# Placement of the Vector engine's waits on the LayerNorm bias semaphores in the phase 1 statistics

A Trainium2 kernel in raw Bass, reviewed for correctness before it was run.

## The reference

~~~python
import numpy as np
import jax
import jax.numpy as jnp
def _softmax(x, axis=-1):
    return jax.nn.softmax(x, axis=axis)
def _gelu(x):
    return jax.nn.gelu(x, approximate=True)
def _silu(x):
    return jax.nn.silu(x)
def _sigmoid(x):
    return jax.nn.sigmoid(x)
def _layernorm(x, axis=-1, eps=1e-05):
    m = jnp.mean(x, axis=axis, keepdims=True)
    v = jnp.var(x, axis=axis, keepdims=True)
    return (x - m) / jnp.sqrt(v + eps)
def _scatter_add(tgt, idx, src, axis=0):
    return tgt.at[idx].add(src)
def _segment_sum(src, seg, n):
    return jax.ops.segment_sum(src, seg, n)
kernel_name = 'mk_decoder_preln_d1_seqx_r8_fc4bb7'
def setup_inputs(seed: int=0):
    np.random.seed(seed)
    _w = jnp.asarray
    def _rec_inputs():
        import jax
        import jax.numpy as jnp
        _rk = jax.random.key(seed)
        x = 0.0002417 + 0.9998 * jax.random.normal(jax.random.fold_in(_rk, 1), (32, 128, 128), jnp.float32)
        _lenS = 128 - jax.random.randint(jax.random.fold_in(_rk, 7), (32,), 0, max(1, 128 // 4) + 1, jnp.int32)
        _lenS2 = 77 - jax.random.randint(jax.random.fold_in(_rk, 8), (32,), 0, max(1, 77 // 4) + 1, jnp.int32)
        _ctx_1024P = jax.random.normal(jax.random.fold_in(_rk, 11), (32, 16, 128), jnp.float32)
        _ctx_1024c = jax.random.dirichlet(jax.random.fold_in(_rk, 511), 0.3 * jnp.ones((16,), jnp.float32), (32, 77))
        _ctx_1024t = jnp.einsum('bsk,bkd->bsd', _ctx_1024c, _ctx_1024P)
        _ctx_1024t = _ctx_1024t * jax.lax.rsqrt(jnp.mean(jnp.square(_ctx_1024t)) + 1e-12) * 0.953939
        ctx_1024 = 7.22013e-05 + 1.00017 * (_ctx_1024t + 0.3 * jax.random.normal(jax.random.fold_in(_rk, 611), (32, 77, 128), jnp.float32))
        return (x, ctx_1024)
    x, ctx_1024 = _rec_inputs()
    def _L0_attn_setup():
        import jax, jax.numpy as jnp
        import numpy as np
        FEATS = 128
        HEAD = 16
        HEAD_DIM = FEATS // HEAD
        EPS = 1e-12
        def _l2norm(t):
            n = jnp.sqrt(jnp.sum(t * t, axis=-1, keepdims=True))
            return t / jnp.maximum(n, EPS)
        key = jax.random.key(seed)
        ks = jax.random.split(key, 10)
        s = 0.02
        inp = {'x': jax.random.normal(ks[0], (4, 256, FEATS), dtype=jnp.float32), 'Wq': jax.random.normal(ks[1], (FEATS, FEATS), dtype=jnp.float32) * s, 'bq': jnp.zeros((FEATS,), dtype=jnp.float32), 'Wk': jax.random.normal(ks[2], (FEATS, FEATS), dtype=jnp.float32) * s, 'bk': jnp.zeros((FEATS,), dtype=jnp.float32), 'Wv': jax.random.normal(ks[3], (FEATS, FEATS), dtype=jnp.float32) * s, 'bv': jnp.zeros((FEATS,), dtype=jnp.float32), 'Wo': jax.random.normal(ks[4], (FEATS, FEATS), dtype=jnp.float32) * s, 'bo': jnp.zeros((FEATS,), dtype=jnp.float32), 'm': jnp.full((HEAD,), 0.5, dtype=jnp.float32)}
        return inp
    _L0_attn_all = _L0_attn_setup()
    _L0_attn_in = {k: v for k, v in _L0_attn_all.items() if k in ('Wq', 'bq', 'Wk', 'bk', 'Wv', 'bv', 'Wo', 'bo', 'm')}
    del _L0_attn_all
    def _L0_xattn_setup():
        import jax, jax.numpy as jnp
        import numpy as np
        EMBED = 128
        HEADS = 16
        HEAD_DIM = EMBED // HEADS
        EXP_DIM = 2 * HEAD_DIM
        def _feature_map(x, fm_w, fm_b):
            z = jnp.einsum('nshd,ed->nshe', x, fm_w) + fm_b
            return jnp.concatenate([jnp.exp(z), jnp.exp(-z)], axis=-1)
        key = jax.random.key(seed)
        ks = jax.random.split(key, 7)
        N, S = (4, 256)
        values = jax.random.normal(ks[0], (N, S, EMBED), dtype=jnp.float32)
        keys_ = jax.random.normal(ks[1], (N, S, EMBED), dtype=jnp.float32)
        query = jax.random.normal(ks[2], (N, S, EMBED), dtype=jnp.float32)
        fm_w = jnp.eye(HEAD_DIM, dtype=jnp.float32) + 0.02 * jax.random.normal(ks[3], (HEAD_DIM, HEAD_DIM), dtype=jnp.float32)
        fm_b = 0.02 * jax.random.normal(ks[4], (HEAD_DIM,), dtype=jnp.float32)
        fc_w = jax.random.normal(ks[5], (EMBED, HEADS * EXP_DIM), dtype=jnp.float32) * (1.0 / np.sqrt(HEADS * EXP_DIM))
        fc_b = jnp.zeros((EMBED,), dtype=jnp.float32)
        return {'values': values, 'keys': keys_, 'query': query, 'fm_w': fm_w, 'fm_b': fm_b, 'fc_w': fc_w, 'fc_b': fc_b}
    _L0_xattn_all = _L0_xattn_setup()
    _L0_xattn_in = {k: v for k, v in _L0_xattn_all.items() if k in ('fm_w', 'fm_b', 'fc_w', 'fc_b')}
    del _L0_xattn_all
    def _L0_ffn_setup():
        import jax, jax.numpy as jnp
        import numpy as np
        B, S, H = (2, 256, 128)
        N, F, SF, K = (16, 128, 512, 1)
        key = jax.random.key(seed)
        ks = jax.random.split(key, 7)
        std = 0.02
        return {'hidden_states': jax.random.normal(ks[0], (B, S, H), dtype=jnp.float32), 'router_w': jax.random.normal(ks[1], (N, H), dtype=jnp.float32) * std, 'gate_up_proj': jax.random.normal(ks[2], (N, H, 2 * F), dtype=jnp.float32) * std, 'down_proj': jax.random.normal(ks[3], (N, F, H), dtype=jnp.float32) * std, 'shared_gate_w': jax.random.normal(ks[4], (SF, H), dtype=jnp.float32) * std, 'shared_up_w': jax.random.normal(ks[5], (SF, H), dtype=jnp.float32) * std, 'shared_down_w': jax.random.normal(ks[6], (H, SF), dtype=jnp.float32) * std}
    _L0_ffn_all = _L0_ffn_setup()
    _L0_ffn_in = {k: v for k, v in _L0_ffn_all.items() if k in ('router_w', 'gate_up_proj', 'down_proj', 'shared_gate_w', 'shared_up_w', 'shared_down_w')}
    del _L0_ffn_all
    return {'x': x, 'ctx_1024': ctx_1024, 'L0_attn_Wq': _L0_attn_in['Wq'], 'L0_attn_bq': _L0_attn_in['bq'], 'L0_attn_Wk': _L0_attn_in['Wk'], 'L0_attn_bk': _L0_attn_in['bk'], 'L0_attn_Wv': _L0_attn_in['Wv'], 'L0_attn_bv': _L0_attn_in['bv'], 'L0_attn_Wo': _L0_attn_in['Wo'], 'L0_attn_bo': _L0_attn_in['bo'], 'L0_attn_m': _L0_attn_in['m'], 'L0_xattn_fm_w': _L0_xattn_in['fm_w'], 'L0_xattn_fm_b': _L0_xattn_in['fm_b'], 'L0_xattn_fc_w': _L0_xattn_in['fc_w'], 'L0_xattn_fc_b': _L0_xattn_in['fc_b'], 'L0_ffn_router_w': _L0_ffn_in['router_w'], 'L0_ffn_gate_up_proj': _L0_ffn_in['gate_up_proj'], 'L0_ffn_down_proj': _L0_ffn_in['down_proj'], 'L0_ffn_shared_gate_w': _L0_ffn_in['shared_gate_w'], 'L0_ffn_shared_up_w': _L0_ffn_in['shared_up_w'], 'L0_ffn_shared_down_w': _L0_ffn_in['shared_down_w']}
def reference(x, ctx_1024, L0_attn_Wq, L0_attn_bq, L0_attn_Wk, L0_attn_bk, L0_attn_Wv, L0_attn_bv, L0_attn_Wo, L0_attn_bo, L0_attn_m, L0_xattn_fm_w, L0_xattn_fm_b, L0_xattn_fc_w, L0_xattn_fc_b, L0_ffn_router_w, L0_ffn_gate_up_proj, L0_ffn_down_proj, L0_ffn_shared_gate_w, L0_ffn_shared_up_w, L0_ffn_shared_down_w):
    import jax
    import jax.numpy as jnp
    def _L0_attn_ref(x, Wq, bq, Wk, bk, Wv, bv, Wo, bo, m):
        import jax, jax.numpy as jnp
        import numpy as np
        FEATS = 128
        HEAD = 16
        HEAD_DIM = FEATS // HEAD
        EPS = 1e-12
        def _l2norm(t):
            n = jnp.sqrt(jnp.sum(t * t, axis=-1, keepdims=True))
            return t / jnp.maximum(n, EPS)
        b, n, f = x.shape
        def proj(W, bias):
            y = x @ W + bias
            return y.reshape(b, n, HEAD, HEAD_DIM).transpose(0, 2, 1, 3)
        q = _l2norm(proj(Wq, bq))
        k = _l2norm(proj(Wk, bk))
        v = proj(Wv, bv)
        sim = jnp.einsum('bhid,bhjd->bhij', q, k)
        sigma_m = jax.nn.sigmoid(m).reshape(1, HEAD, 1, 1)
        scaling = jnp.asarray(n, dtype=x.dtype) ** sigma_m
        attn = sim / scaling
        out = jnp.einsum('bhij,bhjd->bhid', attn, v)
        out = out.transpose(0, 2, 1, 3).reshape(b, n, f)
        return out @ Wo + bo
    def _L0_xattn_ref(values, keys, query, fm_w, fm_b, fc_w, fc_b):
        import jax, jax.numpy as jnp
        import numpy as np
        EMBED = 128
        HEADS = 16
        HEAD_DIM = EMBED // HEADS
        EXP_DIM = 2 * HEAD_DIM
        def _feature_map(x, fm_w, fm_b):
            z = jnp.einsum('nshd,ed->nshe', x, fm_w) + fm_b
            return jnp.concatenate([jnp.exp(z), jnp.exp(-z)], axis=-1)
        N, S, _ = query.shape
        v = values.reshape(N, -1, HEADS, HEAD_DIM)
        k = keys.reshape(N, -1, HEADS, HEAD_DIM)
        q = query.reshape(N, -1, HEADS, HEAD_DIM)
        v, k, q = (_feature_map(x, fm_w, fm_b) for x in (v, k, q))
        scores = jnp.einsum('nqhd,nkhd->nhqk', q, k) / jnp.sqrt(jnp.float32(EMBED))
        attn = jax.nn.softmax(scores, axis=-1)
        out = jnp.einsum('nhql,nlhd->nqhd', attn, v)
        out = out.reshape(N, S, HEADS * EXP_DIM)
        return out @ fc_w.T + fc_b
    def _L0_ffn_ref(hidden_states, router_w, gate_up_proj, down_proj, shared_gate_w, shared_up_w, shared_down_w):
        import jax, jax.numpy as jnp
        import numpy as np
        B, S, H = (2, 256, 128)
        N, F, SF, K = (16, 128, 512, 1)
        b, s, h = hidden_states.shape
        hidden = hidden_states.reshape(-1, h)
        t = hidden.shape[0]
        logits = hidden @ router_w.T
        top_vals, top_idx = jax.lax.top_k(logits, K)
        scores = jnp.full_like(logits, -jnp.inf)
        scores = scores.at[jnp.arange(t)[:, None], top_idx].set(top_vals)
        scores = jax.nn.sigmoid(scores.astype(jnp.float32)).astype(hidden.dtype)
        routed_in = hidden[None, :, :] * scores.T[:, :, None]
        gate_up = jnp.einsum('nth,nhf->ntf', routed_in, gate_up_proj)
        gate, up = jnp.split(gate_up, 2, axis=-1)
        routed_out = jnp.einsum('ntf,nfh->nth', up * jax.nn.silu(gate), down_proj)
        expert_sum = routed_out.sum(axis=0)
        shared = jax.nn.silu(hidden @ shared_gate_w.T) * (hidden @ shared_up_w.T) @ shared_down_w.T
        return (shared + expert_sum).reshape(b, s, h)
    x = x + _L0_attn_ref(_layernorm(x, axis=-1), L0_attn_Wq, L0_attn_bq, L0_attn_Wk, L0_attn_bk, L0_attn_Wv, L0_attn_bv, L0_attn_Wo, L0_attn_bo, L0_attn_m)
    x = x + _L0_xattn_ref(ctx_1024, ctx_1024, _layernorm(x, axis=-1), L0_xattn_fm_w, L0_xattn_fm_b, L0_xattn_fc_w, L0_xattn_fc_b)
    x = x + _L0_ffn_ref(_layernorm(x, axis=-1), L0_ffn_router_w, L0_ffn_gate_up_proj, L0_ffn_down_proj, L0_ffn_shared_gate_w, L0_ffn_shared_up_w, L0_ffn_shared_down_w)
    return x
_drawn_inputs = setup_inputs
def setup_inputs(seed=0):
    import zlib
    import numpy as np
    out = dict(_drawn_inputs(seed))
    spreads = {'L0_attn_bq': (0.0, 0.742),
     'L0_attn_bk': (0.0, 0.4),
     'L0_attn_bv': (0.0, 0.411),
     'L0_attn_bo': (0.0, 0.1),
     'L0_attn_m': (0.5, 0.6),
     'L0_xattn_fc_b': (0.0, 0.8)}
    factors = {'L0_attn_Wk': 3.65,
     'L0_attn_Wv': 4.106,
     'L0_ffn_router_w': 8.0,
     'L0_ffn_gate_up_proj': 8.0,
     'L0_ffn_down_proj': 8.0,
     'L0_ffn_shared_gate_w': 8.0,
     'L0_ffn_shared_up_w': 8.0,
     'L0_ffn_shared_down_w': 8.0}
    for name, (base, spread) in spreads.items():
        noise = np.random.default_rng([zlib.crc32(name.encode()), seed]).standard_normal(out[name].shape)
        drawn = base * np.exp(spread * noise) if base else spread * noise
        out[name] = jnp.asarray(drawn.astype(out[name].dtype))
    for name, factor in factors.items():
        out[name] = (out[name] * factor).astype(out[name].dtype)
    return out
~~~

## The kernel before

This version passed the check below.

Parts that the change does not touch are left out, as marked.

~~~python
import math
from contextlib import ExitStack
import concourse.bass as bass
from concourse import mybir
ALU = mybir.AluOpType
ACT = mybir.ActivationFunctionType
AX = mybir.AxisListType
F32 = mybir.dt.float32
BF16 = mybir.dt.bfloat16
I32 = mybir.dt.int32
U32 = mybir.dt.uint32
P = 128
HEADS, HD = 16, 8
EX = 2 * HD
HALF = HEADS // 2
LN_EPS, L2_EPS = 1e-5, 1e-12
PARTS = 3
Q_PART = (0, 0, 0, 1, 1, 2)
K_PART = (0, 1, 2, 0, 1, 0)
Q_PART = (0, 0, 0, 1, 1, 2)
K_PART = (0, 1, 2, 0, 1, 0)
ROWS = len(Q_PART) * EX
SHIFT_ROWS = ROWS + PARTS
def decoder_layer(nc, t, out):
    B, S, D = t["x"].shape
    KEYS = t["ctx_1024"].shape[1]
    EXPERTS, _, FF3 = t["expert_w"].shape
    FF = FF3 // 3
    SF = t["shared_gateT"].shape[1]
    CH = SF // P
    TOK = B * S
    JP = 4
    NG = B // JP
    GT = JP * S
    JK = JP * KEYS
    JA = 2
    NA = B // JA
    NBUF = 4
    AHEAD = 4
    RING = 8
    TILES = TOK // P + EXPERTS
    SLOTS = TILES * P
    ROW = D + 4
    assert S == D == P and FF == P and HEADS * HD == D and GT == 512
    SCORE_SCALE = float(D) ** -0.5
    UNITS = ((0, 6), (6, 11), (11, 16))
    with ExitStack() as ctx:
        def sb(name, shape, dt=F32):
            return ctx.enter_context(nc.sbuf_tensor(name, shape, dt))
        def arena(name, size):
            start = nc.sbuf_base
            ctx.enter_context(nc.sbuf_tensor(name, [P, size // 4], F32))
            def phase():
                at = [start]
                def place(n, shape, dt=F32):
                    tile = nc.alloc_sbuf_tensor_at(n, shape, dt, offset=at[0])
                    words = 1
                    for d in shape[1:]:
                        words *= d
                    at[0] += -(-words * mybir.dt.size(dt) // 32) * 32
                    assert at[0] <= start + size, (n, at[0] - start)
                    return tile
                return place
            return phase
        def sem(name):
            return ctx.enter_context(nc.semaphore(name))
        bank = [ctx.enter_context(nc.psum_tensor(f"bank{i}", [P, 512], F32)) for i in range(8)]
        qparts = nc.dram_tensor("qparts", (NG, PARTS, EX, HEADS, GT), BF16).ap()
        kparts = nc.dram_tensor("kparts", (NG, PARTS, EX, HEADS, JK), BF16).ap()
        sorted_in = nc.dram_tensor("sorted_in", (SLOTS, ROW), F32).ap()
        routed = nc.dram_tensor("routed", (TOK + SLOTS, D), F32).ap()
        ident = sb("ident_s", [P, P])
        ident_b = sb("ident_b", [P, P], BF16)
        headmask = sb("headmask_s", [P, P])
        signs = sb("signs_s", [P, 2, P])
        signcol = sb("signcol_s", [P, 1])
        before_f = sb("before_f", [P, P])
        before = sb("before_b", [P, P], BF16)
        ones_b = sb("ones_b", [P, P], BF16)
        expert_no = sb("expert_no", [P, EXPERTS])
        tile_no = sb("tile_no", [P, TILES])
        token_no = sb("token_no", [P, B], I32)
        slot_no = sb("slot_no_s", [P, TILES], I32)
        wqkv = sb("wqkv", [P, 3 * D])
        bqkv = sb("bqkv", [P, 3 * D])
        wo = sb("wo", [P, D])
        bo = sb("bo", [P, D])
        m_col = sb("m_col", [P, 1])
        inv_scale = sb("inv_scale", [P, 4])
        map_w = sb("map_w", [P, 2, P])
        map_b = sb("map_b", [P, 2])
        fcw = sb("fcw", [P, 2, D])
        fcb = sb("fcb", [P, D])
        rw = sb("rw", [P, EXPERTS])
        sg = sb("sg", [P, SF])
        su = sb("su", [P, SF])
        sd = sb("sd", [P, CH, D])
        eps = sb("eps", [P, 1])
        eps_p = sb("eps_p", [P, 1])
        power = sb("power", [P, 1])
        carrier = sb("carrier", [P, 1])
        xs = sb("xs", [P, B, D])
        xT_at = nc.sbuf_base
        xT = sb("xT", [P, TOK])
        vals = sb("vals", [KEYS, B, HEADS, EX + 1])
        stats3 = sb("stats3", [P, B, 6])
        mv = sb("mv", [P, B, 2])
        std = sb("std", [P, B])
        rstd = sb("rstd", [P, B])
        xn = [sb(f"xn{i}", [P, JP, D]) for i in range(2)]
        s = {}
        for n in ("const_in", "weights_in", "fill_set", "filled", "std2m", "map_ready", "esc", "esc_dve",
                  "inv_ready", "stat1", "mean1", "std1", "rstd1", "bias1", "xn1", "xT1p", "xT1", "qkvp", "qkv1",
                  "sq1", "ss1", "nmax1", "rn1", "qkn1", "qTp", "qT1", "kvp", "mt1", "mwp", "mw1", "yp",
                  "xb1", "x1", "stat2", "mean2", "std2", "rstd2", "bias2", "xn2", "xT2p", "xT2", "zqp", "qf", "qhi",
                  "qres", "qmid", "qlo", "ctxTp", "ctxT", "zkp", "kf", "khi", "kres", "kmid", "klo", "vp", "v_ready",
                  "ap", "amax", "mhi", "mres", "mmid", "mlo", "mTp", "mT", "bp", "expd", "avp", "avs",
                  "ones_rows", "ones_in", "std1m", "set", "tavp", "rden", "avn", "t2p", "t2", "fcp", "x2", "stat3", "mean3",
                  "xb2", "std3", "xn3", "h_kept", "hTp", "hT", "lgp", "lgT", "lgtp", "lg", "r_step", "oh", "rankp",
                  "escore", "sc_ready", "pos", "rows", "scat", "etile", "gup", "silu", "act", "downp", "x3", "tTp",
                  "tT", "tgup", "tsilu", "tact", "tyd", "ty", "res_add", "res_out"):
            s[n] = sem(n)
        x_in = [sem(f"x_in{i}") for i in range(2)]
        c_in = [sem(f"c_in{i}") for i in range(2)]
        parts_in = [sem(f"parts_in{k}") for k in range(2)]
        early_in = [sem(f"early_in{i}") for i in range(2)]
        m_in = [sem(f"m_in{i}") for i in range(2)]
        q_sent = [[sem(f"q_sent{par}_{hf}") for hf in range(2)] for par in range(2)]
        k_sent = [[sem(f"k_sent{par}_{hf}") for hf in range(2)] for par in range(2)]
        t_in = [sem(f"t_in{i}") for i in range(RING)]
        t_out = [sem(f"t_out{i}") for i in range(RING)]
        y_in = [sem(f"y_in{i}") for i in range(NG // 2)]
        def seqs(tile, g, n=JP):
            return tile[:, bass.ds(g * n, n)]
        def is_first(g):
            return isinstance(g, int) and g == 0
        def wait_on_copy(v, semaphore, value):
            v.wait_ge(semaphore, value)
            v.tensor_copy(carrier[:], eps[:])
        CONSTS = [(ident, "ident"), (headmask, "headmask"), (signs, "signs"), (signcol, "signcol"),
                  (before_f, "before"), (expert_no, "expert_no"), (tile_no, "tile_no"), (token_no, "token_no"), (slot_no, "slot_no"),
                  (map_w, "fm_wT"), (map_b[:, 0:1], "fm_b"), (m_col, "m_col"),
                  (wqkv[:, 0:D], "L0_attn_Wq"), (wqkv[:, D:2 * D], "L0_attn_Wk"), (wqkv[:, 2 * D:3 * D], "L0_attn_Wv"),
                  (wo, "L0_attn_Wo")]
        ROWS_BCAST = [(bqkv[:, 0:D], "L0_attn_bq"), (bqkv[:, D:2 * D], "L0_attn_bk"),
                      (bqkv[:, 2 * D:3 * D], "L0_attn_bv"), (bo[:], "L0_attn_bo"), (fcb[:], "L0_xattn_fc_b")]
        LATE = [(fcw, "fc_wT"), (rw, "router_wT"), (sg, "shared_gateT"), (su, "shared_upT"), (sd, "shared_downT")]
        def ap_of(a):
            return a if isinstance(a, bass.AP) else a[:]
        def sp_phase0(sp):
            sp.dma_start(xs[:, 0:JP], x_seq(0)).then_inc(x_in[0], 16)
            for dst, name in CONSTS:
                sp.dma_start(ap_of(dst), t[name]).then_inc(s["const_in"], 16)
            for dst, name in ROWS_BCAST:
                sp.dma_start(dst, t[name].rearrange("(o f) -> o f", o=1).broadcast_to([P, D])).then_inc(s["const_in"], 16)
        N_CONST = 16 * (len(CONSTS) + len(ROWS_BCAST))
        def dve_phase0(v):
            v.memset(eps[:], LN_EPS)
            v.memset(ones_b[:], 1.0)
            v.memset(vals[:], 1.0).then_inc(s["set"], 1)
            v.wait_ge(s["const_in"], N_CONST)
            v.tensor_copy(ident_b[:], ident[:])
            v.tensor_copy(before[:], before_f[:])
            v.tensor_tensor(map_w[:], map_w[:], signs[:], ALU.mult).then_inc(s["map_ready"], 1)
            v.tensor_tensor(map_b[:, 1:2], map_b[:, 0:1], signcol[:], ALU.mult).then_inc(s["map_ready"], 1)
            v.wait_ge(s["esc"], 1)
            v.tensor_scalar(inv_scale[:, 1:2], inv_scale[:, 0:1], 1.0, None, ALU.add).then_inc(s["esc_dve"], 1)
            v.wait_ge(s["esc_dve"], 1)
            v.reciprocal(inv_scale[:, 2:3], inv_scale[:, 1:2]).then_inc(s["esc_dve"], 1)
        def act_phase0(a):
            a.wait_ge(s["const_in"], N_CONST)
            a.activation(inv_scale[:, 0:1], m_col[:], ACT.Exp, scale=-1.0).then_inc(s["esc"], 1)
            a.wait_ge(s["esc_dve"], 2)
            a.activation(inv_scale[:, 3:4], inv_scale[:, 2:3], ACT.Exp, scale=-math.log(float(S))).then_inc(s["inv_ready"], 1)
        def x_seq(g):
            return t["x"][bass.ds(g * JP, JP)].rearrange("b p f -> p b f")
        qkv_at = nc.sbuf_base
        qkv = [sb(f"qkv{i}", [P, JP, 3 * D]) for i in range(2)]
        ctx_s = [sb(f"ctx{i}", [KEYS, JP, D]) for i in range(2)]
        early = arena("early", 32768)
        sb1 = early()
        ln_stats = [sb1(f"ln_stats{k}", [P, JP, 6]) for k in range(2)]
        ln_mv = [sb1(f"ln_mv{k}", [P, JP, 2]) for k in range(2)]
        ln_std = [sb1(f"ln_std{k}", [P, JP]) for k in range(2)]
        ln_rstd = [sb1(f"ln_rstd{k}", [P, JP]) for k in range(2)]
        ln_mean = [sb1(f"ln_mean{k}", [P, JP]) for k in range(2)]
        ln_bias = [sb1(f"ln_bias{k}", [P, JP]) for k in range(2)]
        xnT = [sb1(f"xnT{i}", [P, GT]) for i in range(2)]
        sq = sb1("sq", [P, JP, 2 * D])
        ss = sb1("ss", [P, JP * 2 * HEADS])
        nrm = sb1("nrm", [P, JP * 2 * HEADS])
        rn = sb1("rn", [P, JP * 2 * HEADS])
        qT = sb1("qT", [P, GT])
        mt = sb1("mt", [P, GT])
        mw = sb1("mw", [P, GT])
        xn2 = [sb1(f"xn2_{i}", [P, JP, D]) for i in range(2)]
        def sp_phase1(sp):
            sp.dma_start(seqs(xs, 1), x_seq(1)).then_inc(x_in[1], 16)
            with sp.Fori(1, NG // 2) as g2:
                for par in range(2):
                    sp.wait_ge(x_in[par], g2 * 16)
                    sp.dma_start(seqs(xs, g2 * 2 + par), x_seq(g2 * 2 + par)).then_inc(x_in[par], 16)
        def loop1(eng, step):
            def group(g2, k):
                if isinstance(g2, int):
                    g = g2 * 2 + k
                    return (g, g % 2, g // 2) if 0 <= g < NG else None
                return (g2 * 2 + k, k % 2, g2 + k // 2)
            def at(g2, k):
                step(group(g2, k + 3), group(g2, k + 2), group(g2, k + 1), group(g2, k))
            for i in range(-3, 0):
                at(0, i)
            with eng.Fori(0, NG // 2 - 2) as g2:
                at(g2, 0)
                at(g2, 1)
            for i in range(NG - 4, NG):
                at(0, i)
        def x_of(g, j):
            return xs[:, bass.ds(g * JP + j, 1)].rearrange("p o f -> p (o f)")
        def dve_phase1(v):
            def statistics(g, k, stat, mean, bias):
                if not is_first(g):
                    v.wait_ge(s[bias], g)
                for j in range(JP):
                    i = v.bn_stats(ln_stats[k][:, j], x_of(g, j))
                i.then_inc(s[stat], 1)
                wait_on_copy(v, s[stat], g + 1)
                for j in range(JP):
                    i = v.bn_aggr(ln_mv[k][:, j], ln_stats[k][:, j])
                i.then_inc(s[mean], 1)
            def step(first, front, middle, back):
                if first:
                    g, par, g2 = first
                    v.wait_ge(x_in[par], g2 * 16 + 16)
                    statistics(g, 0, "stat1", "mean1", "bias1")
                if middle:
                    g, par, _ = middle
                    v.wait_ge(s["sq1"], g + 1)
                    v.tensor_reduce(ss[:], sq[:].rearrange("p j (h d) -> p (j h) d", d=HD), AX.X, ALU.add).then_inc(s["ss1"], 1)
                    v.wait_ge(s["ss1"], g + 1)
                    if not is_first(g):
                        v.wait_ge(s["rn1"], g)
                    v.tensor_scalar(nrm[:], ss[:], L2_EPS * L2_EPS, None, ALU.max).then_inc(s["nmax1"], 1)
                if back:
                    g, par, _ = back
                    v.wait_ge(s["yp"], g + 1)
                    v.wait_ge(s["xb1"], g + 1)
                    x_g = seqs(xs, g).rearrange("p j f -> p (j f)")
                    v.tensor_tensor(x_g, bank[7][:], x_g, ALU.add).then_inc(s["x1"], 1)
                    wait_on_copy(v, s["x1"], g + 1)
                    statistics(g, 1, "stat2", "mean2", "bias2")
                if front:
                    g, par, _ = front
                    for j in range(JP):
                        v.wait_ge(s["qkvp"], g * JP + (j + 1))
                        v.tensor_tensor(qkv[par][:, j], bank[1 + j][:, 0:3 * D], bqkv[:], ALU.add).then_inc(s["qkv1"], 1)
                if middle:
                    g, par, _ = middle
                    v.wait_ge(s["kvp"], g + 1)
                    v.scalar_tensor_tensor(out=mt[:].rearrange("p (j f) -> p j f", j=JP),
                                           in0=bank[6][:].rearrange("p (j f) -> p j f", j=JP), scalar=inv_scale[:, 3:4],
                                           in1=headmask[:].rearrange("p (o f) -> p o f", o=1).broadcast_to([P, JP, P]),
                                           op0=ALU.mult, op1=ALU.mult).then_inc(s["mt1"], 1)
            v.wait_ge(s["inv_ready"], 1)
            loop1(v, step)
        def act_phase1(a):
            def normalise(g, k, bias_s, dst, done):
                a.wait_ge(s[bias_s], g + 1)
                for j in range(JP):
                    i = a.activation(dst[:, j], x_of(g, j), ACT.Identity, scale=ln_rstd[k][:, j:j + 1], bias=ln_bias[k][:, j:j + 1])
                i.then_inc(s[done], 1)
            def step(first, front, middle, back):
                if middle:
                    g, par, _ = middle
                    a.wait_ge(s["qkv1"], g * JP + JP)
                    a.activation(sq[:], qkv[par][:, :, 0:2 * D], ACT.Square).then_inc(s["sq1"], 1)
                if front:
                    g, par, _ = front
                    a.wait_ge(s["xT1p"], g + 1)
                    a.copy(xnT[par][:], bank[0][:]).then_inc(s["xT1"], 1)
                if first:
                    g, par, _ = first
                    normalise(g, 0, "bias1", xn[par], "xn1")
                if back:
                    g, par, _ = back
                    normalise(g, 1, "bias2", xn2[par], "xn2")
                if middle:
                    g = middle[0]
                    a.wait_ge(s["qTp"], g + 1)
                    a.copy(qT[:], bank[5][:]).then_inc(s["qT1"], 1)
                if back:
                    g = back[0]
                    a.wait_ge(s["xT2p"], g + 1)
                    a.copy(xT[:, bass.ds(g * GT, GT)], bank[7][:]).then_inc(s["xT2"], 1)
                if middle:
                    g = middle[0]
                    a.wait_ge(s["mwp"], g + 1)
                    a.copy(mw[:], bank[6][:]).then_inc(s["mw1"], 1)
            a.wait_ge(s["set"], 1)
            loop1(a, step)
        def pool_phase1(p):
            def scale_and_bias(g, k, mean, std_s, rstd_s, bias_s):
                p.wait_ge(s[mean], g + 1)
                if k == 1 and not is_first(g):
                    p.wait_ge(s["xn2"], g)
                p.tensor_tensor(ln_std[k][:], ln_mv[k][:, :, 1], eps[:].broadcast_to([P, JP]), ALU.add).then_inc(s[std_s], 1)
                p.wait_ge(s[std_s], g + 1)
                p.tensor_tensor(ln_rstd[k][:], ln_std[k][:], power[:].broadcast_to([P, JP]), ALU.pow).then_inc(s[rstd_s], 1)
                p.wait_ge(s[rstd_s], g + 1)
                p.tensor_tensor(ln_mean[k][:], ln_mv[k][:, :, 0], ln_rstd[k][:], ALU.mult).then_inc(s[std_s + "m"], 1)
                p.wait_ge(s[std_s + "m"], g + 1)
                p.tensor_tensor(ln_bias[k][:], eps_p[:].broadcast_to([P, JP]), ln_mean[k][:], ALU.subtract).then_inc(s[bias_s], 1)
            def step(first, front, middle, back):
                if first:
                    scale_and_bias(first[0], 0, "mean1", "std1", "rstd1", "bias1")
                if middle:
                    g, par, _ = middle
                    p.wait_ge(s["nmax1"], g + 1)
                    p.tensor_tensor(rn[:], nrm[:], power[:].broadcast_to([P, JP * 2 * HEADS]), ALU.pow).then_inc(s["rn1"], 1)
                    p.wait_ge(s["rn1"], g + 1)
                    for j in range(JP):
                        qk = qkv[par][:, j, 0:2 * D].rearrange("p (h d) -> p h d", d=HD)
                        r = rn[:, j * 2 * HEADS:(j + 1) * 2 * HEADS].rearrange("p (h o) -> p h o", o=1).broadcast_to([P, 2 * HEADS, HD])
                        p.tensor_tensor(qk, qk, r, ALU.mult).then_inc(s["qkn1"], 1)
                if back:
                    scale_and_bias(back[0], 1, "mean2", "std2", "rstd2", "bias2")
                if first:
                    g = first[0]
                    p.wait_ge(s["xn1"], g + 1)
                    p.tensor_tensor(seqs(xs, g), seqs(xs, g),
                                    bo[:].rearrange("p (o f) -> p o f", o=1).broadcast_to([P, JP, D]), ALU.add).then_inc(s["xb1"], 1)
            p.wait_ge(s["const_in"], N_CONST)
            loop1(p, step)
        def pe_phase1(pe):
            def keep_streaming(n):
                for _ in range(n):
                    pe.matmul(bank[0][:, 0:3 * D], ident[:], wqkv[:], start=True, stop=True)
            def step(first, front, middle, back):
                if back:
                    g = back[0]
                    pe.wait_ge(s["qT1"], g + 1)
                    pe.wait_ge(s["mw1"], g + 1)
                    for j in range(JP):
                        i = pe.matmul(bank[7][:, j * P:(j + 1) * P], qT[:, j * P:(j + 1) * P], mw[:, j * P:(j + 1) * P],
                                      start=True, stop=True)
                    i.then_inc(s["yp"], 1)
                if front:
                    g, par, _ = front
                    pe.wait_ge(s["xn1"], g + 1)
                    for j in range(JP):
                        i = pe.transpose(bank[0][:, j * P:(j + 1) * P], xn[par][:, j], ident[:])
                    i.then_inc(s["xT1p"], 1)
                    pe.wait_ge(s["xT1"], g + 1)
                    if not is_first(g):
                        pe.wait_ge(s["qkv1"], g * JP)
                    for j in range(JP):
                        pe.matmul(bank[1 + j][:, 0:3 * D], xnT[par][:, j * P:(j + 1) * P], wqkv[:],
                                  start=True, stop=True).then_inc(s["qkvp"], 1)
                if middle:
                    g, par, _ = middle
                    keep_streaming(2)
                    for j in range(JP):
                        pe.wait_ge(s["qkn1"], g * JP + (j + 1))
                        i = pe.transpose(bank[5][:, j * P:(j + 1) * P], qkv[par][:, j, 0:D], ident[:])
                        if j == JP - 1:
                            i.then_inc(s["qTp"], 1)
                        i = pe.matmul(bank[6][:, j * P:(j + 1) * P], qkv[par][:, j, 2 * D:3 * D], qkv[par][:, j, D:2 * D],
                                      start=True, stop=True)
                    i.then_inc(s["kvp"], 1)
                if back:
                    g, par, _ = back
                    keep_streaming(3)
                    pe.wait_ge(s["xn2"], g + 1)
                    for j in range(JP):
                        i = pe.transpose(bank[7][:, j * P:(j + 1) * P], xn2[par][:, j], ident[:])
                    i.then_inc(s["xT2p"], 1)
                if middle:
                    g = middle[0]
                    pe.wait_ge(s["mt1"], g + 1)
                    for j in range(JP):
                        i = pe.matmul(bank[6][:, j * P:(j + 1) * P], mt[:, j * P:(j + 1) * P], wo[:], start=True, stop=True)
                    i.then_inc(s["mwp"], 1)
            pe.wait_ge(s["const_in"], N_CONST)
            loop1(pe, step)
        sb2 = early()
        ctxT = sb2("ctxT_s", [P, JK])
        qf = [[qkv[par][:].rearrange("p j f -> p (j f)")[:, hf * GT:(hf + 1) * GT] for hf in range(2)] for par in range(2)]
        kf = [[sb2(f"kf{par}_{hf}", [P, JK])[:] for hf in range(2)] for par in range(2)]
        qpart = [[sb2(f"qpart{par}_{hf}", [P, PARTS, GT], BF16) for hf in range(2)] for par in range(2)]
        kpart = [[sb2(f"kpart{par}_{hf}", [P, PARTS, JK], BF16) for hf in range(2)] for par in range(2)]
        res_q = [sb2(f"res_q{hf}", [P, GT]) for hf in range(2)]
        res_k = [sb2(f"res_k{hf}", [P, JK]) for hf in range(2)]
        def loop2(eng, body):
            for par in range(2):
                body(par, par, 0)
            with eng.Fori(1, NG // 2) as g2:
                for par in range(2):
                    body(g2 * 2 + par, par, g2)
        def sp_phase2(sp):
            def ctx_load(g, par):
                sp.dma_start(ctx_s[par][:], t["ctx_1024"][bass.ds(g * JP, JP)].rearrange("b p f -> p b f")).then_inc(c_in[par], 16)
            for par in range(2):
                ctx_load(par, par)
            def sent(par, n):
                for hf in range(2):
                    sp.wait_ge(q_sent[par][hf], n * 16)
                    sp.wait_ge(k_sent[par][hf], n * 16)
            def body(g):
                par = g % 2
                for hf in range(2):
                    sp.wait_ge(s["klo"], g * 2 + (hf + 1))
                    sp.dma_start(kparts[g, :, hf * HD:(hf + 1) * HD].rearrange("a e h t -> (e h) a t"),
                                 kpart[par][hf][:]).then_inc(k_sent[par][hf], 16)
                for hf in range(2):
                    sp.wait_ge(s["qlo"], g * 2 + (hf + 1))
                    sp.dma_start(qparts[g, :, hf * HD:(hf + 1) * HD].rearrange("a e h t -> (e h) a t"),
                                 qpart[par][hf][:]).then_inc(q_sent[par][hf], 16)
            for g in range(NG):
                if g < NG - 2:
                    sp.wait_ge(s["ctxTp"], g + 1)
                    ctx_load(g + 2, g % 2)
                if g == 2:
                    sent(0, 1)
                if g == 5:
                    sent(1, 2)
                if g >= 2:
                    for i in range(2):
                        load(sp, (g - 2) // 3, (g - 2) % 3 * 2 + i)
                body(g)
        def all_sent(eng, n):
            for par in range(2):
                for hf in range(2):
                    eng.wait_ge(q_sent[par][hf], n * 16)
                    eng.wait_ge(k_sent[par][hf], n * 16)
        def pe_phase2(pe):
            def body(g, par, g2):
                first = is_first(g)
                pe.wait_ge(c_in[par], g2 * 16 + 16)
                for j in range(JP):
                    i = pe.transpose(bank[0][:, j * KEYS:(j + 1) * KEYS], ctx_s[par][:, j], ident[0:KEYS, 0:KEYS])
                i.then_inc(s["ctxTp"], 1)
                pe.wait_ge(s["ctxT"], g + 1)
                if not first:
                    pe.wait_ge(s["khi"], g * 2)
                for hf in range(2):
                    pe.matmul(bank[1 + hf][:, 0:JK], map_w[:, hf], ctxT[:], start=True, stop=True).then_inc(s["zkp"], 1)
                if not first:
                    pe.wait_ge(s["qhi"], g * 2)
                for hf in range(2):
                    pe.matmul(bank[3 + hf][:], map_w[:, hf], xT[:, bass.ds(g * GT, GT)],
                              start=True, stop=True).then_inc(s["zqp"], 1)
                pe.wait_ge(s["kf"], g * 2 + 2)
                if not first:
                    pe.wait_ge(s["v_ready"], g * 2)
                for hf in range(2):
# ... lines 456 to 461 left out
        def act_phase2(a):
            def features(g, par, g2, hf, z, f, part, zp, f_done, hi_done, lo, sent):
                a.wait_ge(s[zp], g * 2 + (hf + 1))
                if not (isinstance(g, int) and g < 2):
                    a.wait_ge(s[lo], g * 2 + (hf - 3))
                a.activation(f, z, ACT.Exp, bias=map_b[:, hf:hf + 1]).then_inc(s[f_done], 1)
                if not (isinstance(g, int) and g < 2):
                    a.wait_ge(sent, g2 * 16)
                a.activation(part[:, 0], z, ACT.Exp, bias=map_b[:, hf:hf + 1]).then_inc(s[hi_done], 1)
            def body(g, par, g2):
                a.wait_ge(s["ctxTp"], g + 1)
# ... lines 473 to 485 left out
        def dve_phase2(v):
            def body(g, par, g2):
                if not is_first(g):
                    v.wait_ge(s["qlo"], g * 2)
                for hf in range(2):
# ... lines 491 to 499 left out
        def pool_phase2(p):
            def body(g, par, g2):
                if not is_first(g):
                    p.wait_ge(s["klo"], g * 2)
                for hf in range(2):
# ... lines 505 to 520 left out
        PROBS = 6
# ... lines 522 to 530 left out
        LOADS = 16 * (len(Q_PART) + len(K_PART))
        HALF_LOADS = LOADS // 2
# ... lines 533 to 556 left out
        AV_BANK = (4, 5)
        FC, MT = slice(2 * P, 3 * P), slice(3 * P, 3 * P + S // 2)
        STEPS = 4 * B
# ... lines 560 to 663 left out
        def dve_phase3(v):
# ... lines 665 to 692 left out
            def add_attention(b):
                v.wait_ge(s["xb2"], b + 1)
                v.wait_ge(s["fcp"], b + 1)
                v.tensor_tensor(xs[:, b], bank[7][:, FC], xs[:, b], ALU.add).then_inc(s["x2"], 1)
            def statistics(b):
                v.bn_stats(stats3[:, b], xs[:, b]).then_inc(s["stat3"], 1)
            v.wait_ge(s["ones_rows"], 1)
# ... lines 700 to 704 left out
            for b in range(B):
# ... lines 706 to 714 left out
                if b >= 2:
                    statistics(b - 2)
            add_attention(B - 2)
            divide(B - 1)
            statistics(B - 2)
            add_attention(B - 1)
            wait_on_copy(v, s["x2"], B)
            statistics(B - 1)
        def act_phase3(a):
            def copy_shift(g):
# ... lines 725 to 778 left out
        N_LG = B * EXPERTS
# ... lines 780 to 817 left out
        def dve_phase4(v):
# ... lines 819 to 919 left out
            def body(n, r, k):
                if not last_tile(n, 1):
                    mul(n + 1, (r + 1) % RING)
                leave(n, r, k)
                if mixed(n, 2) is not None:
                    mixed_gated(mixed(n, 2))
                if mixed(n, 5) is not None and mixed(n, 5) % CH == CH - 1:
                    mixed_add(ALONE + mixed(n, 5) // CH)
            mul(0, 0)
# ... lines 929 to 935 left out
        BK_GATE, BK_UP, BK_DOWN = (0, 1), (2, 7), (3, 4)
        BK_LOGITS, BK_LG = (2, 5), 6
        BK_RANK, BK_COUNT = 5, 6
        SCALED = -(-B // (2 * CH - 1))
        ALONE = NG - 2
        PACE = TILES // ((NG - ALONE) * CH)
        MIX_GATE, MIX_UP, MIX_DOWN = 6, 7, 5
        TILE_TURN, TILE_DOWN = 0, (1, 4)
# ... lines 944 to 956 left out
        def act_phase4(a):
            a.wait_ge(s["mean3"], 1)
            a.activation(std[:], mv[:, :, 1], ACT.Sqrt, bias=eps[:]).then_inc(s["std3"], 1)
            for i in range(NG + 1):
                if i < NG:
# ... lines 962 to 970 left out
            def shared(g, par):
                for c in range(CH):
                    a.wait_ge(s["gup"], g * CH + (c + 1))
                    if not (is_first(g) and c < 2):
                        a.wait_ge(s["act"], g * CH + (c - 1))
                    a.activation(s_g[c % 2][:], bank[BK_GATE[c % 2]][:], ACT.Silu).then_inc(s["silu"], 1)
# ... lines 977 to 994 left out
            def body(n, r, k):
                if not last_tile(n, 2):
                    turned(n + 2, (r + 2) % RING)
                if not last_tile(n, 1):
                    gated(n + 1, (r + 1) % RING)
                if mixed(n, 2) is not None:
                    mixed_silu(mixed(n, 2))
                if n >= 2 and not last_tile(n, RING - 2):
                    load_rows(n + (RING - 2), (r + RING - 2) % RING)
            def load_rows(n, r):
# ... lines 1005 to 1033 left out
        def pe_phase4(pe):
# ... lines 1035 to 1058 left out
            def shared(g, par):
                first = is_first(g)
                for c in range(CH):
                    if not (first and c < 2):
                        pe.wait_ge(s["act"], g * CH + (c - 1))
                    pe.matmul(bank[BK_GATE[c % 2]][:], sg[:, c * P:(c + 1) * P], xT[:, bass.ds(g * GT, GT)], start=True, stop=True)
                    pe.matmul(bank[BK_UP[c % 2]][:], su[:, c * P:(c + 1) * P], xT[:, bass.ds(g * GT, GT)],
                              start=True, stop=True).then_inc(s["gup"], 1)
                    if c > 0:
                        down(g, par, c - 1)
                    elif not first:
                        down(g - 1, 1 - par, CH - 1)
                    if first and c == 1:
# ... lines 1072 to 1108 left out
            def body(n, r, k):
                if not last_tile(n, 1):
                    gate_up(n + 1, (r + 1) % RING)
                if not last_tile(n, 2):
                    turn(n + 2, (r + 2) % RING, (n + 2) // RING)
                pe.wait_ge(s["tact"], n + 1)
# ... lines 1115 to 1118 left out
                pe.matmul(bank[TILE_DOWN[r % 2]][:, 0:D], t_act[r % 2][:], t_w[r][:, 2 * FF:FF3], start=True, stop=True).then_inc(s["tyd"], 1)
                if mixed(n, 0) is not None:
                    mixed_gate(mixed(n, 0))
                if mixed(n, 1) is not None:
                    mixed_up(mixed(n, 1))
                if mixed(n, 4) is not None:
                    mixed_down(mixed(n, 4))
            turn(0, 0, 0)
# ... lines 1127 to 1205 left out
def kernel(**inputs):
# ... lines 1207 to 1210 left out
    B, S, D = x.shape
# ... lines 1212 to 1219 left out
    arrays["fm_wT"] = np.tile(np.repeat(fm_w.T, HEADS, axis=1), (HEADS, 2)).reshape(P, 2, P)
# ... lines 1221 to 1235 left out
    arrays["expert_no"] = np.tile(np.arange(experts, dtype=f32), (P, 1))
    arrays["tile_no"] = np.tile(np.arange(tiles, dtype=f32), (P, 1))
# ... lines 1238 to 1241 left out
    for name, a in arrays.items():
        a = np.ascontiguousarray(a)
        feed[f"in_{name}"] = a
        t[name] = nc.dram_tensor(f"in_{name}", a.shape, mybir.dt.from_np(a.dtype), kind="ExternalInput").ap()
    out = nc.dram_tensor("out_x", (B, S, D), F32, kind="ExternalOutput").ap()
# ... lines 1247 to 1250 left out
~~~

## The change

Phase 1 computes two LayerNorms per group of four sequences: the Vector engine takes the statistics and GpSimd turns them into a scale and a bias. The change takes the buffer-reuse wait out of `statistics`, so that the `bn_stats` chain no longer starts with it. For the first norm the wait on `bias1` now rides on a small carrier copy ahead of the `x_in` wait. For the second norm the wait on `bias2` joins the other waits in front of the residual add.

~~~diff
--- before.py
+++ after.py
@@ -217,11 +217,9 @@
                 at(0, i)
         def x_of(g, j):
             return xs[:, bass.ds(g * JP + j, 1)].rearrange("p o f -> p (o f)")
         def dve_phase1(v):
-            def statistics(g, k, stat, mean, bias):
-                if not is_first(g):
-                    v.wait_ge(s[bias], g)
+            def statistics(g, k, stat, mean):
                 for j in range(JP):
                     i = v.bn_stats(ln_stats[k][:, j], x_of(g, j))
                 i.then_inc(s[stat], 1)
                 wait_on_copy(v, s[stat], g + 1)
@@ -230,10 +228,12 @@
                 i.then_inc(s[mean], 1)
             def step(first, front, middle, back):
                 if first:
                     g, par, g2 = first
+                    if not is_first(g):
+                        wait_on_copy(v, s["bias1"], g)
                     v.wait_ge(x_in[par], g2 * 16 + 16)
-                    statistics(g, 0, "stat1", "mean1", "bias1")
+                    statistics(g, 0, "stat1", "mean1")
                 if middle:
                     g, par, _ = middle
                     v.wait_ge(s["sq1"], g + 1)
                     v.tensor_reduce(ss[:], sq[:].rearrange("p j (h d) -> p (j h) d", d=HD), AX.X, ALU.add).then_inc(s["ss1"], 1)
@@ -244,12 +244,14 @@
                 if back:
                     g, par, _ = back
                     v.wait_ge(s["yp"], g + 1)
                     v.wait_ge(s["xb1"], g + 1)
+                    if not is_first(g):
+                        v.wait_ge(s["bias2"], g)
                     x_g = seqs(xs, g).rearrange("p j f -> p (j f)")
                     v.tensor_tensor(x_g, bank[7][:], x_g, ALU.add).then_inc(s["x1"], 1)
                     wait_on_copy(v, s["x1"], g + 1)
-                    statistics(g, 1, "stat2", "mean2", "bias2")
+                    statistics(g, 1, "stat2", "mean2")
                 if front:
                     g, par, _ = front
                     for j in range(JP):
                         v.wait_ge(s["qkvp"], g * JP + (j + 1))
~~~

## The check

The check is the build for the chip, then a run in the instruction-level simulator with its race detector on. The run must end, and the outputs must be finite and agree with the reference within bounds. The ways it can end:

A. it passes
B. a data race: two accesses to the same memory (SBUF, PSUM or DRAM) that nothing orders, a PSUM bank conflict among them
C. a semaphore race: a wait that different increments can meet, or an increment or clear that is not ordered with a wait and can change what the wait sees
D. deadlock or hang: instructions wait on each other for ever, whether the build finds the cycle, the simulator stops, or the run times out
E. NaN or inf turns up in an output or on the way
F. wrong values: finite, but they differ from the reference by more than the check allows
G. a read of memory that was never written or still holds another tile's data, or an access out of bounds
H. the build refuses the kernel: no space, an operand or instruction that the hardware rules do not allow, or a check of the builder such as low-precision accumulation
I. the chip stops the program with an error

## The review, before the run

**What the moved waits protect.** `ln_stats[k]` and `ln_mv[k]` are single buffers per norm. For group g, `bn_stats` overwrites what `bn_aggr` of g-1 read. `bn_aggr` then overwrites `ln_mv[k]`, which GpSimd reads in the `ln_std` and `ln_mean` operations.

GpSimd raises `bias_s` last, after its waits on `std_s`, `rstd_s` and `std_s + "m"`. A count of g therefore proves that all its reads for g-1 are done. It also proves that the Vector `bn_aggr` of g-1 finished, because GpSimd began with `p.wait_ge(s[mean], g + 1)`.

**Is the protection still there?** In `first`, `wait_on_copy(v, s["bias1"], g)` precedes `bn_stats` on the same in-order queue. In `back`, `v.wait_ge(s["bias2"], g)` precedes the add, the `x1` copy and `bn_stats`. Each wait moved earlier within one engine, so no ordering that `bn_stats` or `bn_aggr` had is lost. Both call sites of `statistics` have their own guard.

**Read of the fresh residual.** The add writes `xs`, then `wait_on_copy(v, s["x1"], g + 1)`, then `bn_stats` reads it. With the `bias2` wait gone, no wait stands between copy and `bn_stats`. In the passing version group 0 had only a wait for `bias2` >= 0 there, which is met at once.

**Counts.** B=32 and JP=4, so NG=8. The steps are i=-3..-1, then 0..3 in the loop (two trips of two), then 4..7. `first` covers groups 0..7 at i=-3..4, and `back` covers groups 0..7 at i=0..7. GpSimd raises each bias semaphore eight times. The Vector's `bias1` waits ask for 1..7, with group 0 skipped by `is_first`. Symbolic g never equals 0 for `first`, where it starts at 3, and the loop's integer-free `back` needs a look.

In the loop, `back` is `group(g2, k)` with symbolic g = 2·g2+k, so the first trip waits for `bias2` >= 0, which is met at once. The old code did the same, and `xb1` and `yp` use g+1.

**Deadlock.** Could `bias2` of g-1 need the add of g?
- GpSimd produces it in the previous step, from `mean2` of g-1, `xn2` of g-2, and its earlier work on `mean1` and `nmax1`.
- The Vector engine emitted that `mean2`, `mean1` and `nmax1` in the previous step.
- `x1` of g has no consumer in that chain, so there is no cycle.

`bias1` of g-1 likewise needs only `mean1` of g-1. SP's `x_in` loads wait on nothing from the Vector engine, so swapping the two waits is harmless.

**Bank 7.** The add reads it after `yp`. TensorE reuses it for the transposes only after `xn2`, which follows `bias2`, `mean2` and the add. The next y product follows `mw1`, which ACT raises after copying bank 7 out. A later add cannot collide.

**Semaphores.** Only GpSimd raises the bias semaphores, one per group, and nothing clears them. The `x_in` scheme is untouched.

**Least trusted place.** The one new access is the carrier copy under `bias1`. Earlier visible copies wait on a Vector semaphore raised after the previous carrier write. This one does not: from the step with `first`=4 on, the last carrier write is the `stat2` copy of the previous step's `back`. `bias1` >= 4 proves only the earlier `mean1`, and the later `qkvp` and `kvp` waits do not cover the `stat2` copy either.

That leaves two writes of `carrier` ordered only by the Vector queue. The Trainium skill's VectorE page says that the next operation starts after the pipeline drains, and that its stale-data hazard is a read after a write. Nothing visible reads `carrier`, and both copies write the same value from `eps`. A race detector would have to object to in-order writes of one engine.

**Other items.** `eps` is set in phase 0. The copy's shape and dtype are those already used, and the arithmetic is unchanged.

Chances: A 87%, B 7%, C 1%, D 2%, E 0.5%, F 1%, G 0.5%, H 1%, I 0%.
Forecast: A

## The result

The version failed with a data race.

~~~text
RaceCondition: Single-core race (core 0)
WRITE(carrier) without proper synchronization with prior op WRITE(carrier) which is DVE instruction #68, but this WRITE is only synchronized with DVE instructions through #67.
Prior Instruction I-5814 : DVE TensorCopy wait:S[stat2]>=R[DVE_tmp_5767] out=[dt.float32@carrier_set:[[1, 128], [1, 1]]] in=[dt.float32@eps_set:[[1, 128], [1, 1]]] 
Current Instruction I-5840 : DVE TensorCopy wait:S[bias1]>=R[DVE_tmp_5754] out=[dt.float32@carrier_set:[[1, 128], [1, 1]]] in=[dt.float32@eps_set:[[1, 128], [1, 1]]] 
~~~

## The repair

A later version passed the same check. Against the failing version:

~~~diff
--- before.py
+++ after.py
@@ -92,19 +92,19 @@
         fcw = sb("fcw", [P, 2, D])
         fcb = sb("fcb", [P, D])
         rw = sb("rw", [P, EXPERTS])
         sg = sb("sg", [P, SF])
         su = sb("su", [P, SF])
         sd = sb("sd", [P, CH, D])
         eps = sb("eps", [P, 1])
         eps_p = sb("eps_p", [P, 1])
         power = sb("power", [P, 1])
-        carrier = sb("carrier", [P, 1])
+        carrier = sb("carrier", [P, 2])
         xs = sb("xs", [P, B, D])
         xT_at = nc.sbuf_base
         xT = sb("xT", [P, TOK])
         vals = sb("vals", [KEYS, B, HEADS, EX + 1])
         stats3 = sb("stats3", [P, B, 6])
         mv = sb("mv", [P, B, 2])
         std = sb("std", [P, B])
         rstd = sb("rstd", [P, B])
         xn = [sb(f"xn{i}", [P, JP, D]) for i in range(2)]
@@ -128,21 +128,21 @@
         q_sent = [[sem(f"q_sent{par}_{hf}") for hf in range(2)] for par in range(2)]
         k_sent = [[sem(f"k_sent{par}_{hf}") for hf in range(2)] for par in range(2)]
         t_in = [sem(f"t_in{i}") for i in range(RING)]
         t_out = [sem(f"t_out{i}") for i in range(RING)]
         y_in = [sem(f"y_in{i}") for i in range(NG // 2)]
         def seqs(tile, g, n=JP):
             return tile[:, bass.ds(g * n, n)]
         def is_first(g):
             return isinstance(g, int) and g == 0
-        def wait_on_copy(v, semaphore, value):
+        def wait_on_copy(v, semaphore, value, k=0):
             v.wait_ge(semaphore, value)
-            v.tensor_copy(carrier[:], eps[:])
+            v.tensor_copy(carrier[:, k:k + 1], eps[:])
         CONSTS = [(ident, "ident"), (headmask, "headmask"), (signs, "signs"), (signcol, "signcol"),
                   (before_f, "before"), (expert_no, "expert_no"), (tile_no, "tile_no"), (token_no, "token_no"), (slot_no, "slot_no"),
                   (map_w, "fm_wT"), (map_b[:, 0:1], "fm_b"), (m_col, "m_col"),
                   (wqkv[:, 0:D], "L0_attn_Wq"), (wqkv[:, D:2 * D], "L0_attn_Wk"), (wqkv[:, 2 * D:3 * D], "L0_attn_Wv"),
                   (wo, "L0_attn_Wo")]
         ROWS_BCAST = [(bqkv[:, 0:D], "L0_attn_bq"), (bqkv[:, D:2 * D], "L0_attn_bk"),
                       (bqkv[:, 2 * D:3 * D], "L0_attn_bv"), (bo[:], "L0_attn_bo"), (fcb[:], "L0_xattn_fc_b")]
         LATE = [(fcw, "fc_wT"), (rw, "router_wT"), (sg, "shared_gateT"), (su, "shared_upT"), (sd, "shared_downT")]
         def ap_of(a):
@@ -224,19 +224,19 @@
                 i.then_inc(s[stat], 1)
                 wait_on_copy(v, s[stat], g + 1)
                 for j in range(JP):
                     i = v.bn_aggr(ln_mv[k][:, j], ln_stats[k][:, j])
                 i.then_inc(s[mean], 1)
             def step(first, front, middle, back):
                 if first:
                     g, par, g2 = first
                     if not is_first(g):
-                        wait_on_copy(v, s["bias1"], g)
+                        wait_on_copy(v, s["bias1"], g, 1)
                     v.wait_ge(x_in[par], g2 * 16 + 16)
                     statistics(g, 0, "stat1", "mean1")
                 if middle:
                     g, par, _ = middle
                     v.wait_ge(s["sq1"], g + 1)
                     v.tensor_reduce(ss[:], sq[:].rearrange("p j (h d) -> p (j h) d", d=HD), AX.X, ALU.add).then_inc(s["ss1"], 1)
                     v.wait_ge(s["ss1"], g + 1)
                     if not is_first(g):
                         v.wait_ge(s["rn1"], g)
~~~

## Which parts matter

Each of these was run through the same check:

- only the part of the repair at lines 101 to 101 (from `carrier = sb("carrier", [P, 1])`) of the failing version: was refused by the build ("AssertionError: tensor_copy free size mismatch: AP[0] has 2 elements per partition, AP[1] has 1 elements per partition /   line 210, in at: step(group(g2, k + 3), group(g2, k + 2), group(g2, k + 1), group(g2, k)) /   line 235, in step: statistics(g, 0, "stat1", "mean1")")
- only the part of the repair at lines 137 to 139 (from `def wait_on_copy(v, semaphore, value):`) of the failing version: failed with a data race, as before
- the repair without its part at lines 101 to 101 (from `carrier = sb("carrier", [P, 1])`) of the failing version: was refused by the build ("IndexError: slice (Some(1), Some(2), None) for dimension 1 is out of range [0, 1] for [128, 1] /   line 212, in loop1: at(0, i) /   line 210, in at: step(group(g2, k + 3), group(g2, k + 2), group(g2, k + 1), group(g2, k))")
- the repair without its part at lines 137 to 139 (from `def wait_on_copy(v, semaphore, value):`) of the failing version: was refused by the build ("AssertionError: tensor_copy free size mismatch: AP[0] has 2 elements per partition, AP[1] has 1 elements per partition /   line 210, in at: step(group(g2, k + 3), group(g2, k + 2), group(g2, k + 1), group(g2, k)) /   line 235, in step: statistics(g, 0, "stat1", "mean1")")
- the repair without its part at lines 233 to 233 (from `wait_on_copy(v, s["bias1"], g)`) of the failing version: failed with a data race, as before

## Why

`wait_on_copy` puts a dummy write on the Vector queue. It waits on a semaphore and then runs `v.tensor_copy(carrier[:], eps[:])`. Every call wrote the same column of `carrier`, so each call must be ordered after the previous call's write.

In the earlier version the phase 1 calls waited only on `stat1`, `x1` and `stat2`. Each of these is raised by a Vector instruction that comes after the previous `carrier` write in the queue. Seeing the new value therefore proved the earlier write finished.

The new line `wait_on_copy(v, s["bias1"], g)` waits on a semaphore that GpSimd raises. GpSimd raises it after `p.wait_ge(s[mean], g + 1)`, so of the Vector queue it proves only the work through `bn_aggr` of the previous group's first norm. That `bn_aggr` comes before the previous step's `back` block.

Counting Vector engine instructions from 1, with phase 0 directly before phase 1:
- Phase 0 has 9 instructions.
- Step i=-3 (`first` group 0) takes 10–18.
- Step i=-2 (`first` 1, `front` 0) takes 19–32.
- Step i=-1 (`first` 2, `middle` 0, `front` 1) takes 33–49.
- In the first loop trip, k=0, `first` group 3 takes 50–59. Its bias copy is 50 and its last `bn_aggr` is 59.
- `middle` then takes 60 and 61.
- `back` group 0 has the add at 62, the `x1` copy at 63, `bn_stats` at 64–67 and the `stat2` copy at 68.

The next step, k=1, starts with the `bias1` copy for group 4. Its wait, `bias1` >= 4, reaches back to 59. The queue's strongest knowledge is the `stat2` wait carried by 68 itself, which proves 67. The `qkvp` and `kvp` waits in between lead back only to 49 (through TensorE's earlier wait on `mt1`) and 61.

Write 68 is thus unproven when the new write to `carrier` is issued. The tool says the same: prior "DVE instruction #68", "only synchronized with DVE instructions through #67". The call sites of the phases are left out, but the count meets both numbers.

The bias copies of groups 1 to 3 are covered. No `back` block precedes them, and the `bias1` they wait for proves a `bn_aggr` that follows the last `carrier` write.

The repair gives the `bias1` copy its own column, with `carrier` as `[P, 2]`, `carrier[:, k:k + 1]` and `wait_on_copy(v, s["bias1"], g, 1)`.
- In column 1, consecutive writes are separated by the `stat1` wait that follows the earlier write in its own step.
- In column 0, the phase 1 writes again wait on Vector semaphores raised after the previous write.

The part runs show that all three pieces are needed. The wider tensor alone is refused for a free-size mismatch. The new helper alone still races, because every call keeps k=0. The repair without the call-site line also races. Without the wider tensor the slice is out of range, and without the new helper the free sizes mismatch.

The repair orders nothing new. It removes the overlap between the two writes, so the conflicting pair no longer exists. No printed line reads `carrier`, so the printed code needs no order between the two copies.

The moved `bias2` wait, the order of the `x_in` wait and the dropped `bias` parameter play no part. The repaired version keeps all of them and passes. Going back to a plain `v.wait_ge(s["bias1"], g)` in that place should also pass (not run).

The evidence does not settle whether other races stood behind this one in the failing run. The passing repair shows that none outlives it.

## On a chip

Probably only the checker objects: both writes put the same `eps` into `carrier`, and no printed line reads `carrier`, so either order leaves the same bytes. The Trainium skill's page "VectorE: DVE Perf Modes" reports stale data on the chip for a same-engine read after a write without a semaphore, and measures no write after write. The claim rests on the printed code, and parts of the kernel are left out.

## The review in hindsight

The review found the exact pair, the step with `first`=4 and the `stat2` copy. It also saw that `bias1` >= 4 proves only the earlier `mean1`. It then chose A and gave B 7%.

The step that went wrong is "A race detector would have to object to in-order writes of one engine." That assumed the detector accepts queue order as synchronisation. Nothing printed said so.

The review leaned on the pipeline drain, but the same skill page says that drain is not a data-visibility fence. It also discounted the hazard because both values are equal and nothing reads them. The check counts accesses that nothing orders, whatever their values.

The code gave a hint before any run. The review itself noted that every earlier visible copy waits on a Vector semaphore raised after the previous `carrier` write. Elsewhere the kernel also waits on its own engine's work, as in `v.wait_ge(s["ss1"], g + 1)`. Among the printed calls of `wait_on_copy`, the new one alone broke that pattern.

## What to carry to other kernels

When a wait is carried by a dummy write to a shared scratch cell, treat that cell as a buffer: every new call must be ordered after the previous call's write. In a hand-synchronised kernel this race detector did not count the Vector engine's program order as completion, even for two writes of the same value. Ask which instruction number the awaited semaphore proves, especially when another engine raises it, and compare that with the last write of the cell. Where the order cannot be proved, a separate cell for the new call removes the overlap with the other calls; check then that the new call's own successive writes to that cell are ordered, and that nothing relies on the order between the cells.
